# A change to a kernel

A Trainium2 kernel in raw Bass. Each change is traced through the code before it is run; then its result is given, and at the end why.

## The inputs

The reference program's inputs, by name, type and shape:

~~~text
x: float32 [64, 128, 64]
adj: float32 [64, 128, 128]
L0_gnn_W1: float32 [150, 64]
L0_gnn_b1: float32 [64]
L0_gnn_W2: float32 [64, 64]
L0_gnn_b2: float32 [64]
L1_gnn_weight: float32 [4, 1, 64, 64]
L1_gnn_bias: float32 [1, 1, 64]
~~~

## The kernel

This version passes the check below. Parts that the changes do not touch are left out, as marked.

~~~python
import numpy as np
import concourse.bass as bass
from concourse import mybir
from contextlib import ExitStack
B, N, F = 64, 128, 64
NRBF = 150
LOG2 = float(np.log(2.0))
EPS = 1e-5
TILES = N // 2
OCT = 8
OCTETS = TILES // OCT
CAPS = [56, 38, 34, 30, 28, 26, 24, 24, 24, 22, 22, 22, 20, 20, 20, 18,
        20, 18, 18, 18, 18, 18, 16, 16, 18, 18, 16, 16, 16, 16, 16, 16,
        16, 16, 16, 14, 14, 14, 14, 14, 14, 14, 14, 14, 14, 14, 14, 14,
        14, 14, 14, 14, 14, 14, 14, 12, 14, 14, 14, 14, 14, 14, 14, 12]
GROUPS = B // 8
SLOTMAX = 64
ORDER = [3, 2, 4, 5, 6, 7, 1, 0]
LEVELS = []
ITEMS = 0
assert ORDER[-1] == 0
for o in ORDER:
    caps = CAPS[OCT * o:OCT * o + OCT]
    for lev in [0] + list(range(1, caps[0] // 2))[::-1 if o == ORDER[-1] else 1]:
        live = sum(c > 2 * lev for c in caps)
        LEVELS.append((o, lev, live, ITEMS))
        ITEMS += live
UB = 8
BI = UB * OCT
NBLK = -(-ITEMS // BI)
assert ITEMS == NBLK * BI
UNITS = NBLK * UB
UC = OCT * 128
SORT_ROUNDS = [[(n, k, -(-CAPS[OCT * ORDER[n // OCT] + n % OCT] // 8))
# ... lines 35 to 37 left out
PARTS = 6
PROWS = UB * 2 * PARTS
ONES = 96
KROWS = ONES + 3
KCH = 3
DMAX = 3.0
ZMAX = 40.0
PMAX = 2.0 ** 60
GBLK = N // (2 * UB)
GSTEPS = UB
LTB = 16
GR = 8
OCTET_END = {o: max(at + live for p, _, live, at in LEVELS if p == o) for o in ORDER}
DZ_ALL = 8 + 3 + OCTETS
def runs_of_unit(q):
    out = []
    for o, lev, live, at in LEVELS:
        a, b = max(at, OCT * q), min(at + live, OCT * q + OCT)
        if a < b:
            out.append((a - OCT * q, b - a, OCT * o + a - at, lev == 0, o))
    return out
def build(nc, x, adj, W1, b1, W2, b2, WL, biasL, c_e, c_f, out):
    f32, bf16, i32 = mybir.dt.float32, mybir.dt.bfloat16, mybir.dt.int32
    ALU = mybir.AluOpType
    ACT = mybir.ActivationFunctionType
    AX = mybir.AxisListType
    ctx = ExitStack()
    with ctx:
        def sb(name, shape, dt=f32):
            return ctx.enter_context(nc.sbuf_tensor(name, shape, dt))
        def pb(name, shape, dt=f32):
            return ctx.enter_context(nc.psum_tensor(name, shape, dt))
        def sem(name):
            return ctx.enter_context(nc.semaphore(name))
        V = sb("V", [128, TILES, N])
        LT = sb("LT", [128, B, N])
        PR = sb("PR", [128, TILES, 128])
        X = sb("X", [128, B, F])
        SRT = sb("SRT", [128, TILES, SLOTMAX])
        D = sb("D", [128, NBLK * BI, 2])
        BUF = sb("BUF", [128, 2, OCT, UB * 2 * PARTS], bf16)
        PT = sb("PT", [128, 2, UC], bf16)
        r1 = sb("r1", [128, BI, 2])
        dd = sb("dd", [128, BI, 2])
        dl = sb("dl", [128, BI, 2])
# ... lines 83 to 94 left out
        b1c = sb("b1c", [128, 1])
        b2c = sb("b2c", [128, 1])
        b2p = sb("b2p", [128, 1])
# ... lines 98 to 100 left out
        diag = sb("diag", [64, 64])
        C1 = sb("C1", [128, F])
# ... lines 103 to 109 left out
        zc = sb("zc", [128, 8])
# ... lines 111 to 116 left out
        def small(buf, k, n=1):
            piece = buf[:, 512 * k:512 * (k + n)]
            return piece.rearrange("p (n b c) -> p n b c", n=n, b=GR) if n > 1 else \
                piece.rearrange("p (b c) -> p b c", b=GR)
# ... lines 121 to 134 left out
        E = ce[:, :].bitcast(bf16).rearrange("p (c u m) -> p c u m", c=KCH, u=UB)
        kbias = cf[:, 0:1]
        ident = cf[:, 1:129]
        fold2 = cf[:, 129:193]
        ncap = cf[:, 193:321]
        e0, t0, h0, tq, phi0 = (cols[:, n:n + 1] for n in range(5))
        adj_o = adj.rearrange("b (o r i) j -> b o r i j", r=OCT, i=2)
        VG = PR[:, 0:OCT, :]
        LNP = V[:, :, :].rearrange("p a n -> p (a n)").rearrange("p (b i) -> p b i", b=B)
# ... lines 144 to 147 left out
        PTP = PTPf[:, :].bitcast(bf16)
        PM = pb("PM", [128, 512])
        QF = Z0[:, :].rearrange("p (b a c) -> p b a c", b=GR, a=2)
        QT = Z1[:, 0:512].rearrange("p (b i) -> p b i", b=GR // 2)
# ... lines 152 to 154 left out
        QO = PM[:, :].rearrange("p (b c) -> p b c", b=GR)
        names = """s_adjv s_adjn s_x s_cst s_w s_zero s_ones s_ident s_setA s_setP s_setD
                   s_arg s_e s_z1 s_t s_h s_z2 s_y s_p s_run s_mx s_mr s_sorted s_gath s_split
                   s_gp s_ptt s_pt s_deg s_d s_stage s_ltt s_ltev s_lt s_chk s_flp s_fl
                   s_lnp s_fold s_v s_ln s_x1 s_xt s_xte s_b3 s_b3e s_b2 s_b2e s_b1 s_b1e s_o s_fin s_out
                   s_rs s_gx s_ch s_gch s_hf s_u1 s_u1b s_xbp s_sq1 s_sq2 s_vs1 s_vs2 s_rs1 s_rs2 s_xc1 s_xc2 s_q3 s_b3c s_b2c s_wl2 s_l2 s_l1 s_l0 s_b2v s_b1v s_sf s_rdy s_wl s_dz g_load g_d g_split g_tr g_pt g_arg g_e g_z g_zb g_sp g_ab g_t g_l g_h g_acc g_ch g_parts s_parts g_done
                   s_vs s_b3h s_xb s_op""".split()
        S = {n: sem(n) for n in names}
        s_adjv = [sem(f"s_adjv{k}") for k in range(OCTETS)]
        s_adjn = [sem(f"s_adjn{k}") for k in range(8)]
        block = ctx.enter_context(nc.Block())
        @block.sync
        def _(sp):
            def rows(n):
                for i2 in range(2):
                    src = adj_o[:, ORDER[n], :, i2, :]
                    sp.dma_start(V[64 * i2:64 * i2 + 64, OCT * ORDER[n]:OCT * ORDER[n] + OCT, :], src)\
                        .then_inc(s_adjv[n], 16)
            rows(0)
            sp.dma_start(cf[:, :], c_f).then_inc(S["s_cst"], 16)
            sp.dma_start(ce[0:KROWS, 0:UB * 128], c_e[:, 0:UB * 128]).then_inc(S["s_cst"], 16)
            sp.wait_ge(S["s_zero"], 1)
            for a in range(2):
                sp.dma_start(w1bd[64 * a:64 * a + 64, 0, 64 * a:64 * a + 64], W1[0:64, :]).then_inc(S["s_w"], 16)
                sp.dma_start(w2bd[64 * a:64 * a + 64, 64 * a:64 * a + 64], W2).then_inc(S["s_w"], 16)
                sp.dma_start(b1c[64 * a:64 * a + 64, :], b1.rearrange("(f a) -> f a", a=1)).then_inc(S["s_w"], 16)
                sp.dma_start(b2c[64 * a:64 * a + 64, :], b2.rearrange("(f a) -> f a", a=1)).then_inc(S["s_w"], 16)
            for n in range(1, OCTETS):
                rows(n)
            for g in range(8):
                sp.dma_start(LT[:, 8 * g:8 * g + 8, :], adj[8 * g:8 * g + 8, :, :].rearrange("b i j -> i b j"))\
                    .then_inc(s_adjn[g], 16)
            sp.dma_start(X[:, :, :], x.rearrange("b i c -> i b c")).then_inc(S["s_x"], 16)
            for a in range(2):
                sp.dma_start(wl[64 * a:64 * a + 64, :, 64 * a:64 * a + 64], WL.rearrange("k a c o -> (a c) k o"))\
                    .then_inc(S["s_wl"], 16)
                for c in range(1, KCH):
                    k = min(64, NRBF - 64 * c)
                    sp.dma_start(w1bd[64 * a:64 * a + k, c, 64 * a:64 * a + 64], W1[64 * c:64 * c + k, :])\
                        .then_inc(S["s_wl"], 16)
            sp.dma_start(biasr[:, :], biasL.rearrange("a b o -> (a b) o").broadcast_to([128, F]))\
                .then_inc(S["s_wl"], 16)
            sp.dma_start(ce[0:KROWS, UB * 128:], c_e[:, UB * 128:]).then_inc(S["s_wl"], 16)
            sp.wait_ge(S["s_fl"], 1)
            general = sp.value_load(flag[0:1, 0:1])
            with sp.If(general != 0):
                with sp.Fori(0, OCTETS) as o:
                    sp.wait_ge(S["g_acc"], GSTEPS * GBLK * o + 1)
                    for i2 in range(2):
                        sp.dma_start(VG[64 * i2:64 * i2 + 64, :, :], adj_o[:, o, :, i2, :])\
                            .then_inc(S["g_load"], 16)
            for g in range(8):
                sp.wait_ge(S["s_fin"], g + 1)
                sp.dma_start(out[8 * g:8 * g + 8, :, :].rearrange("b i c -> i b c"), X[:, 8 * g:8 * g + 8, :])\
                    .then_inc(S["s_out"], 16)
            sp.wait_ge(S["s_out"], 8 * 16)
        @block.scalar
        def _(act):
            act.preload_act_table_set("natural_log_exp_and_others")
            act.wait_ge(S["s_cst"], 32)
            act.wait_ge(S["s_w"], 8 * 16)
            nc.scalar.activation(e0, kbias, ACT.Exp).then_inc(S["s_setA"], 1)
            act.wait_ge(S["s_setP"], 3)
            nc.scalar.activation(t0, PM[:, 2:3], ACT.Exp, bias=b1c[:, :]).then_inc(S["s_setA"], 1)
            act.wait_ge(S["s_setA"], 2)
            nc.scalar.activation(h0, t0, ACT.Ln, bias=1.0).then_inc(S["s_setA"], 1)
            act.wait_ge(S["s_setP"], 4)
            act.wait_ge(S["s_setD"], 3)
            nc.scalar.activation(tq, PM[:, 3:4], ACT.Exp, bias=b2p[:, :]).then_inc(S["s_setA"], 1)
            act.wait_ge(S["s_setA"], 4)
            nc.scalar.activation(phi0, tq, ACT.Ln, bias=1.0).then_inc(S["s_setA"], 1)
            def exp_rbf(q, k):
                act.wait_ge(S["s_arg"], q + 1)
                nc.scalar.activation(e[:, k, :], Z0[:, :], ACT.Exp).then_inc(S["s_e"], 1)
            def exp_z1(q, k):
                act.wait_ge(S["s_z1"], q + 1)
                act.wait_ge(S["s_h"], q) if not isinstance(q, int) or q else None
                nc.scalar.activation(t[:, :], Z1[:, :], ACT.Exp, bias=b1c[:, :]).then_inc(S["s_t"], 1)
            def ln_z1(q, k):
                act.wait_ge(S["s_t"], q + 1)
                nc.scalar.activation(h[:, k, :], t[:, :], ACT.Ln, bias=1.0).then_inc(S["s_h"], 1)
            def exp_z2(q, k, wait=True):
                act.wait_ge(S["s_z2"], q + 1)
                if wait:
                    act.wait_ge(S["s_p"], q - 1)
                nc.scalar.activation(y[:, k, :], Z2[:, :], ACT.Exp, bias=b2p[:, :]).then_inc(S["s_y"], 1)
            for q in range(4):
                exp_rbf(q, q % 2)
                if q >= 1:
                    exp_z1(q - 1, (q - 1) % 2)
                if q >= 3:
                    exp_z2(q - 3, (q - 3) % 2, wait=False)
                if q >= 1:
                    ln_z1(q - 1, (q - 1) % 2)
            exp_rbf(4, 0)
            exp_z1(3, 1)
            exp_z2(1, 1, wait=False)
# ... lines 252 to 262 left out
            def logs(o):
                act.wait_ge(S["s_p"], -(-OCTET_END[o] // OCT))
                nc.scalar.activation(LNP.rearrange("p b (t i) -> p t i b", i=2)[:, OCT * o:OCT * o + OCT],
                                     PR[:, OCT * o:OCT * o + OCT, :].rearrange("p t (i b) -> p t i b", i=2),
                                     ACT.Ln).then_inc(S["s_lnp"], 1)
            for k in range(2):
                q = UNITS - 2 + k
# ... lines 270 to 285 left out
            with act.If(general != 0):
                with act.Fori(0, OCTETS * GBLK * GSTEPS) as m:
                    for c in range(KCH):
                        act.wait_ge(S["g_arg"], KCH * m + c + 1)
                        nc.scalar.activation(e[:, 0, :], Z0[:, :], ACT.Exp).then_inc(S["g_e"], 1)
                    for layer in range(2):
                        act.wait_ge(S["g_ab"], 2 * m + layer + 1)
                        nc.scalar.activation(t[:, :], y[:, 0, :], ACT.Exp, scale=-1.0).then_inc(S["g_t"], 1)
                        act.wait_ge(S["g_t"], 2 * m + layer + 1)
                        nc.scalar.activation(h[:, 1, :], t[:, :], ACT.Ln, bias=1.0).then_inc(S["g_l"], 1)
                act.wait_ge(S["g_done"], 1)
            act.wait_ge(S["s_fl"], 1)
            def copy_x1t(g):
                act.wait_ge(S["s_xt"], g + 1)
                nc.scalar.activation(x1t[:, g % 2, :, :], QT, ACT.Copy).then_inc(S["s_xte"], 1)
            def copy_half(g):
                act.wait_ge(S["s_fold"], g + 1)
                if g >= 1:
                    act.wait_ge(S["s_u1"], g)
                nc.scalar.activation(half, QF[:, :, 0, :], ACT.Copy).then_inc(S["s_hf"], 1)
            def copy_b3(g):
                act.wait_ge(S["s_q3"], g + 1)
                if g >= 2:
                    act.wait_ge(S["s_b1v"], g - 1)
                nc.scalar.activation(b3s[:, g % 2, :, :], Q3, ACT.Copy).then_inc(S["s_b3c"], 1)
            def squares1(g):
                act.wait_ge(S["s_xc1"], g + 1)
                if g >= 1:
                    act.wait_ge(S["s_vs1"], g)
                nc.scalar.activation(sq1, xc1, ACT.Square).then_inc(S["s_sq1"], 1)
            def copy_b2(g):
                act.wait_ge(S["s_l2"], g + 1)
                if g >= 2:
                    act.wait_ge(S["s_xb"], g - 1)
                nc.scalar.activation(b2s[:, g % 2, :, :], Q2, ACT.Copy).then_inc(S["s_b2c"], 1)
            def squares2(g):
                act.wait_ge(S["s_xc2"], g + 1)
                if g >= 1:
                    act.wait_ge(S["s_vs2"], g)
                nc.scalar.activation(sq2, xc2, ACT.Square).then_inc(S["s_sq2"], 1)
# ... lines 326 to 344 left out
                    copy_b2(g)
                squares2(g - 1)
        @block.tensor
        def _(pe):
            def mm(o, w, r, start=True, stop=True):
                return nc.tensor.matmul(o, w, r, start=start, stop=stop)
            def setup():
                pe.wait_ge(S["s_w"], 8 * 16)
                pe.wait_ge(S["s_setD"], 2)
                mm(PM[:, 0:1], w2bd[:, :], nl2[:, :]).then_inc(S["s_setP"], 1)
                mm(PM[:, 1:2], w1abs[:, :], onec[:, :]).then_inc(S["s_setP"], 1)
                pe.wait_ge(S["s_setA"], 1)
                pe.wait_ge(S["s_setD"], 4)
                mm(PM[:, 2:3], w1bd[:, 0, :], e0).then_inc(S["s_setP"], 1)
                pe.wait_ge(S["s_setA"], 3)
                mm(PM[:, 3:4], w2bd[:, :], h0).then_inc(S["s_setP"], 1)
                pe.wait_ge(S["s_setD"], 5)
                mm(PM[:, 64:128], ncap[0:64, :], diag[:, :]).then_inc(S["s_setP"], 1)
            def args(q, u, k, first=False):
                if not first:
                    pe.wait_ge(S["s_e"], q)
                for c in range(2):
                    last = mm(Z0[:, 512 * c:512 * c + 512], E[0:KROWS, 0, u, :],
                              PT[0:KROWS, k, 512 * c:512 * c + 512])
                last.then_inc(S["s_arg"], 1)
            def layer1(q, u):
                pe.wait_ge(S["s_e"], q + 1)
                pe.wait_ge(S["s_t"], q)
                for c in range(2):
                    last = mm(Z1[:, 512 * c:512 * c + 512], w1bd[:, 0, :], e[:, u % 2, 512 * c:512 * c + 512])
                last.then_inc(S["s_z1"], 1)
            def layer2(q, u):
                pe.wait_ge(S["s_h"], q + 1)
                pe.wait_ge(S["s_y"], q)
                for c in range(2):
                    last = mm(Z2[:, 512 * c:512 * c + 512], w2bd[:, :], h[:, u % 2, 512 * c:512 * c + 512])
                last.then_inc(S["s_z2"], 1)
            def transpose_block(bk, k):
                pe.wait_ge(S["s_split"], bk + 1)
                for r in range(OCT):
                    last = nc.tensor.transpose(PTP[0:PROWS, 128 * r:128 * r + 128], BUF[:, k, r, :], identb[:, :])
                last.then_inc(S["s_ptt"], 1)
            def transpose_lap(n, k):
                pe.wait_ge(S["s_stage"], n + 1)
                pe.wait_ge(S["s_ltev"], n)
                for g in range(4):
                    last = nc.tensor.transpose(PM[:, 128 * g:128 * g + 128], stage[:, k, g, :], ident)
                last.then_inc(S["s_ltt"], 1)
            setup()
            pe.wait_ge(S["s_ident"], 2)
            pe.wait_ge(S["s_ones"], 1)
            transpose_block(0, 0)
            pe.wait_ge(S["s_pt"], 1)
            args(0, 0, 0, first=True)
            def block_body(bk, k, first=False, last=False, lap=True):
                for u in range(UB):
                    q = UB * bk + u
                    if lap and u in (3, 7):
                        transpose_lap(2 * (bk - 1) + (u == 7), int(u == 7))
                    if u == 4 and not last:
                        transpose_block(bk + 1, 1 - k)
                    if u < UB - 1:
                        args(q + 1, u + 1, k)
                    elif not last:
                        pe.wait_ge(S["s_pt"], bk + 2)
                        args(q + 1, 0, 1 - k)
                    layer1(q, u)
                    if not (first and u < 2):
                        layer2(q - 2, u)
            block_body(0, 0, first=True, lap=False)
            pe.wait_ge(S["s_setD"], 6)
            for bk in range(1, NBLK):
                block_body(bk, bk % 2, last=bk == NBLK - 1)
            layer2(UNITS - 2, 0)
            layer2(UNITS - 1, 1)
            pe.wait_ge(S["s_chk"], 1)
            mm(PM[0:1, 0:1], flagc[:, 7:8], onec[:, :]).then_inc(S["s_flp"], 1)
            pe.wait_ge(S["s_lnp"], OCTETS)
            pe.wait_ge(S["s_lt"], LTB)
# ... lines 424 to 426 left out
            with pe.If(general != 0):
                with pe.Fori(0, OCTETS * GBLK) as n:
                    pe.wait_ge(S["g_split"], n + 1)
                    for r in range(OCT):
                        last = nc.tensor.transpose(PTP[0:PROWS, 128 * r:128 * r + 128], BUF[:, 0, r, :], identb[:, :])
# ... lines 432 to 453 left out
            def fold(g):
                if g >= 1:
                    pe.wait_ge(S["s_hf"], g)
                    pe.wait_ge(S["s_sf"], g)
                for b in range(GR):
                    last = nc.tensor.transpose(QF[:, b, :, :].rearrange("p a c -> p (a c)"), LNP[:, GR * g + b, :],
                                               ident)
                last.then_inc(S["s_fold"], 1)
            def term(o, g, w, what):
                for b in range(0, GR, 2):
                    last = mm(o[:, b:b + 2, :], x1t[:, g % 2, b // 2, :], wl[:, w, :], stop=what is None)
                    if what is not None:
                        mm(o[:, b, :], LT[:, GR * g + b, :], what[:, b, :], start=False, stop=False)
                        last = mm(o[:, b + 1, :], LT[:, GR * g + b + 1, :], what[:, b + 1, :], start=False)
                return last
            def transpose_x1(g):
                pe.wait_ge(S["s_x1"], g + 1)
                for b in range(0, GR, 2):
                    last = nc.tensor.transpose(QT[:, b // 2, :],
                                               x1s[:, g % 2, b:b + 2, :].rearrange("p b c -> p (b c)"), ident)
                last.then_inc(S["s_xt"], 1)
            def make_b3(g):
                pe.wait_ge(S["s_xte"], g + 1)
                term(Q3, g, 3, None).then_inc(S["s_q3"], 1)
            def make_b2(g):
                pe.wait_ge(S["s_b3c"], g + 1)
                term(Q2, g, 2, b3s[:, g % 2, :, :]).then_inc(S["s_l2"], 1)
            def make_b1(g):
                pe.wait_ge(S["s_b2c"], g + 1)
                term(Q1, g, 1, b2s[:, g % 2, :, :]).then_inc(S["s_l1"], 1)
            def make_result(g):
                pe.wait_ge(S["s_b1v"], g + 1)
                if g >= 1:
                    pe.wait_ge(S["s_o"], g)
                term(QO, g, 0, b1s).then_inc(S["s_l0"], 1)
# ... lines 489 to 508 left out
        def _(dve):
            V_ = nc.vector
            chain = [0]
            def link(ins):
                chain[0] += 1
                ins.then_inc(S["s_ch"], 1)
                dve.wait_ge(S["s_ch"], chain[0])
            V_.memset(nl2[:, :], -LOG2)
            V_.memset(onec[:, :], 1.0).then_inc(S["s_setD"], 1)
            def sort_round(first, k, rounds):
                if first % OCT == 0 and k == 0:
                    dve.wait_ge(s_adjv[first // OCT], 32)
                pair = [OCT * ORDER[n // OCT] + n % OCT for n in (first, first + 1)]
                for a in pair:
                    last = V_.max(SRT[:, a, 8 * k:8 * k + 8], V[:, a, :])
                if k == rounds - 1:
                    last.then_inc(S["s_sorted"], 1)
                else:
                    link(last)
                    for a in pair:
                        mr = V_.match_replace(V[:, a, :], SRT[:, a, 8 * k:8 * k + 8], V[:, a, :], 0.0)
                    link(mr)
            for step in SORT_ROUNDS[0]:
                sort_round(*step)
            dve.wait_ge(S["s_cst"], 32)
            V_.tensor_copy(identb[:, :], ident).then_inc(S["s_ident"], 1)
            V_.tensor_scalar(ident2[:, :], ident, 2.0, None, ALU.mult).then_inc(S["s_ident"], 1)
            dve.wait_ge(S["s_w"], 8 * 16)
            V_.scalar_tensor_tensor(w1abs[:, :], w1bd[:, 0, :], -1.0, w1bd[:, 0, :], ALU.mult, ALU.max)\
                .then_inc(S["s_setD"], 1)
            V_.memset(PT[ONES:KROWS, :, :], 1.0).then_inc(S["s_ones"], 1)
            dve.wait_ge(S["s_setP"], 2)
            V_.tensor_tensor(b2p[:, :], PM[:, 0:1], b2c[:, :], ALU.add).then_inc(S["s_setD"], 1)
            link(V_.scalar_tensor_tensor(zc[:, 0:1], b1c[:, :], -1.0, b1c[:, :], ALU.mult, ALU.max))
            V_.tensor_tensor(zc[:, 1:2], PM[:, 1:2], zc[:, 0:1], ALU.add).then_inc(S["s_setD"], 1)
            dve.wait_ge(S["s_setA"], 5)
            V_.tensor_scalar(diag[:, :], ident[0:64, 0:64], phi0[0:64, :], None, ALU.mult).then_inc(S["s_setD"], 1)
            dve.wait_ge(S["s_setP"], 5)
            V_.tensor_scalar(C1[:, :], PM[:, 64:128], 1.0 - N * LOG2, None, ALU.add).then_inc(S["s_setD"], 1)
            def evac_block(bk):
                dve.wait_ge(S["s_ptt"], bk + 1)
                if bk >= 2:
                    dve.wait_ge(S["s_arg"], UB * (bk - 1))
                V_.tensor_copy(PT[0:PROWS, bk % 2, :], PTP[0:PROWS, :]).then_inc(S["s_pt"], 1)
            def evac_lap(n):
                dve.wait_ge(S["s_ltt"], n + 1)
                dve.wait_ge(S["s_d"], 1 + n // 8)
                V_.tensor_tensor(LT[:, 4 * n:4 * n + 4, :], PM[:, :].rearrange("p (g i) -> p g i", g=4),
                                 dinv[:, 4 * n:4 * n + 4].unsqueeze(2).broadcast_to([128, 4, 128]), ALU.mult)\
                    .then_inc(S["s_ltev"], 1)
            counts = [0]
            def after_count():
                if counts[0]:
                    dve.wait_ge(S["s_dz"], counts[0])
                counts[0] += 1
            def kept_checks():
                dve.wait_ge(S["s_gath"], 1)
                for n in range(2):
                    at = NBLK * BI // 2 * n
                    after_count()
                    V_.tensor_scalar(junk[:, 0:NBLK * BI],
                                     D[:, at:at + NBLK * BI // 2, :].rearrange("p f s -> p (f s)"),
                                     0.0, 0.0, ALU.is_equal, ALU.add, accum_out=okz[:, 8 + n:9 + n])\
                        .then_inc(S["s_dz"], 1)
                after_count()
                V_.tensor_reduce(flagc[:, 0:1], D[:, :, :], AX.XY, ALU.max).then_inc(S["s_dz"], 1)
            def products_check(o):
                after_count()
                V_.tensor_scalar(junk[:, :], PR[:, OCT * o:OCT * o + OCT, :].rearrange("p t m -> p (t m)"), PMAX,
                                 0.0, ALU.is_le, ALU.add, accum_out=okc[:, o:o + 1]).then_inc(S["s_dz"], 1)
            def check_all_but_last():
                dve.wait_ge(S["s_dz"], DZ_ALL - 1)
                V_.tensor_reduce(flagc[:, 1:2], okz[:, 0:8], AX.X, ALU.add)
                V_.tensor_reduce(flagc[:, 2:3], okz[:, 8:10], AX.X, ALU.add)
                link(V_.tensor_reduce(zc[:, 2:3], okc[:, 1:OCTETS], AX.X, ALU.add))
                link(V_.tensor_tensor(flagc[:, 3:4], flagc[:, 2:3], flagc[:, 1:2], ALU.subtract))
                link(V_.tensor_tensor(flagc[:, 5:6], flagc[:, 3:4], zc[:, 2:3], ALU.subtract))
                link(V_.tensor_scalar(flagc[:, 4:5], flagc[:, 0:1], DMAX, None, ALU.is_le))
                link(V_.scalar_tensor_tensor(flagc[:, 6:7], zc[:, 1:2], ZMAX, flagc[:, 4:5], ALU.is_le, ALU.add))
                link(V_.tensor_tensor(flagc[:, 5:6], flagc[:, 5:6], flagc[:, 6:7], ALU.subtract))
                link(V_.tensor_scalar(flagc[:, 5:6], flagc[:, 5:6],
                                      float(2 + OCTETS * UC + B * N - 2 * NBLK * BI), None, ALU.add))
            evac_block(0)
            for step in SORT_ROUNDS[1]:
                sort_round(*step)
            runs_done = 0
            for bk in range(NBLK):
                for u in range(UB):
                    q = UB * bk + u
                    if u == 2 and bk + 1 < NBLK:
                        evac_block(bk + 1)
                    if bk == 0:
                        dve.wait_ge(s_adjn[u], 16)
                        V_.tensor_reduce(deg[:, 8 * u:8 * u + 8], LT[:, 8 * u:8 * u + 8, :], AX.X, ALU.add)\
                            .then_inc(S["s_deg"], 1)
                    if bk == 1:
                        after_count()
                        V_.tensor_scalar(junk[:, :], LT[:, 8 * u:8 * u + 8, :].rearrange("p b j -> p (b j)"), 0.0,
                                         0.0, ALU.is_equal, ALU.add, accum_out=okz[:, u:u + 1]).then_inc(S["s_dz"], 1)
                    if bk >= 1 and u in (2, 6):
                        evac_lap(2 * (bk - 1) + (u == 6))
                    if q == UNITS - 8:
                        dve.wait_ge(S["s_wl"], 8 * 16)
                        V_.tensor_scalar(wl[:, 0, :], wl[:, 0, :], 2.0, None, ALU.mult).then_inc(S["s_wl2"], 1)
                    if q == UNITS - 6:
                        kept_checks()
# ... lines 615 to 639 left out
            dve.wait_ge(S["s_flp"], 1)
            V_.tensor_copy(flag[:, :], PM[0:1, 0:1]).then_inc(S["s_fl"], 1)
            dve.wait_ge(S["s_fl"], 1)
            general = dve.value_load(flag[0:1, 0:1])
            with dve.If(general != 0):
                dve.wait_ge(S["s_lnp"], OCTETS)
                V_.memset(V[:, :, :], 0.0).then_inc(S["g_acc"], 1)
                with dve.Fori(0, OCTETS) as o:
                    with dve.Fori(0, GBLK) as c:
# ... lines 649 to 653 left out
                        dve.wait_ge(S["g_tr"], n + 1)
                        V_.tensor_copy(PT[0:PROWS, 0, :], PTP[0:PROWS, :]).then_inc(S["g_pt"], 1)
                        with dve.Fori(0, GSTEPS) as u:
                            m = GSTEPS * n + u
# ... lines 658 to 672 left out
                            V_.tensor_tensor(sums, sums, h[:, 0, :].rearrange("p (i b) -> p i b", b=B), ALU.add)\
                                .then_inc(S["g_acc"], 1)
                V_.memset(C1[:, :], 1.0 - N * LOG2).then_inc(S["g_done"], 1)
                dve.wait_ge(S["g_done"], 1)
            wide = [128, GR, F]
            def centre(src, dst, k):
                link(V_.tensor_reduce(sm[:, k, :], src, AX.X, ALU.add))
                return V_.scalar_tensor_tensor(dst, sm[:, k, :].unsqueeze(2).broadcast_to(wide), -1.0 / F, src,
                                               ALU.mult, ALU.add)
            def start1(g):
                dve.wait_ge(S["s_u1"], g + 1)
                if g >= 1:
                    dve.wait_ge(S["s_xc1"], g)
                V_.tensor_tensor(v, QF[:, :, 1, :], v2, ALU.add).then_inc(S["s_sf"], 1)
                dve.wait_ge(S["s_sf"], g + 1)
                link(V_.tensor_tensor(v, v, X[:, GR * g:GR * g + GR, :], ALU.mult))
                if g >= 1:
                    dve.wait_ge(S["s_x1"], g)
                centre(v, xc1, 0).then_inc(S["s_xc1"], 1)
            dve.wait_ge(S["s_x"], 16)
            for g in range(-2, GROUPS + 2):
                if 0 <= g + 1 < GROUPS:
                    dve.wait_ge(S["s_sq1"], g + 2)
                    V_.tensor_reduce(vs[:, 0, :], sq1, AX.X, ALU.add).then_inc(S["s_vs1"], 1)
                if 0 <= g - 2 < GROUPS:
                    dve.wait_ge(S["s_sq2"], g - 1)
                    V_.tensor_reduce(vs[:, 1, :], sq2, AX.X, ALU.add).then_inc(S["s_vs2"], 1)
                if 0 <= g - 1 < GROUPS:
                    dve.wait_ge(S["s_l1"], g)
                    V_.tensor_tensor(b1s, Q1, b3s[:, (g - 1) % 2, :, :], ALU.subtract).then_inc(S["s_b1v"], 1)
                if 0 <= g + 1 < GROUPS:
                    dve.wait_ge(S["s_rs1"], g + 2)
                    if g + 1 >= 2:
                        dve.wait_ge(S["s_xbp"], g)
                    V_.tensor_tensor(x1s[:, (g + 1) % 2, :, :], xc1, rs[:, 0, :].unsqueeze(2).broadcast_to(wide),
                                     ALU.mult).then_inc(S["s_x1"], 1)
                if g + 2 < GROUPS:
                    start1(g + 2)
                if 0 <= g - 2 < GROUPS:
                    dve.wait_ge(S["s_rs2"], g - 1)
                    V_.tensor_tensor(X[:, GR * (g - 2):GR * (g - 1), :], xc2,
                                     rs[:, 1, :].unsqueeze(2).broadcast_to(wide), ALU.mult).then_inc(S["s_fin"], 1)
                if 0 <= g - 1 < GROUPS:
                    dve.wait_ge(S["s_l0"], g)
# ... lines 717 to 726 left out
        def _(pool):
            G = nc.gpsimd
            G.memset(w1bd[:, :, :], 0.0)
            G.memset(w2bd[:, :], 0.0)
            G.memset(wl[:, :, :], 0.0)
            G.memset(mhalf[:, :], -0.5).then_inc(S["s_zero"], 1)
            chain = [0]
            def link(ins):
                chain[0] += 1
                ins.then_inc(S["s_gch"], 1)
                pool.wait_ge(S["s_gch"], chain[0])
            def gather(bk):
                for o, lev, live, at in LEVELS:
                    if BI * bk <= at < BI * bk + BI:
                        pool.wait_ge(S["s_sorted"], OCT // 2 * (ORDER.index(o) + 1))
                        last = G.tensor_copy(D[:, at:at + live, :],
                                             SRT[:, OCT * o:OCT * o + live, 2 * lev:2 * lev + 2])
                return last
            def block_views(k, first):
                shape = "p (u r) s -> p u r s"
                return (BUF[:, k, :, :].rearrange("p r (u a s) -> p a u r s", u=UB, a=PARTS),
                        D[:, first:first + BI, :].rearrange(shape, u=UB), dd[:, :, :].rearrange(shape, u=UB),
                        r1[:, :, :].rearrange(shape, u=UB), dl[:, :, :].rearrange(shape, u=UB))
            def first_parts(part, dist, square, rest, rest2):
                G.tensor_tensor(square, dist, dist, ALU.mult)
                G.tensor_copy(part[:, 0], dist)
                return G.tensor_tensor(part[:, 3], dist, dist, ALU.mult)
            def second_parts(part, dist, square, rest, rest2):
                G.tensor_tensor(rest, dist, part[:, 0], ALU.subtract)
                G.tensor_tensor(part[:, 1], dist, part[:, 0], ALU.subtract)
                G.tensor_tensor(rest2, square, part[:, 3], ALU.subtract)
                return G.tensor_tensor(part[:, 4], square, part[:, 3], ALU.subtract)
            def third_parts(part, dist, square, rest, rest2):
                G.tensor_tensor(part[:, 2], rest, part[:, 1], ALU.subtract)
                return G.tensor_tensor(part[:, 5], rest2, part[:, 4], ALU.subtract)
            def split(bk):
                if bk >= 2:
                    pool.wait_ge(S["s_ptt"], bk - 1)
                if bk:
                    pool.wait_ge(S["s_split"], bk)
                views = block_views(bk % 2, BI * bk)
                first_parts(*views).then_inc(S["s_parts"], 1)
                pool.wait_ge(S["s_parts"], 2 * bk + 1)
                second_parts(*views).then_inc(S["s_parts"], 1)
                pool.wait_ge(S["s_parts"], 2 * bk + 2)
                third_parts(*views).then_inc(S["s_split"], 1)
            def scale_rows(n):
                if n >= 2:
                    pool.wait_ge(S["s_ltt"], n - 1)
                G.tensor_tensor(stage[:, n % 2, :, :], LT[:, 4 * n:4 * n + 4, :],
                                dinv2[:, 4 * n:4 * n + 4].unsqueeze(2).broadcast_to([128, 4, 128]), ALU.mult)\
                    .then_inc(S["s_stage"], 1)
            def add_diagonal(n):
                if n:
                    pool.wait_ge(S["s_lt"], n)
                link(G.tensor_tensor(ie[:, :, :], ident2[:, :].unsqueeze(1).broadcast_to([128, 4, 128]),
                                     enz[:, 4 * n:4 * n + 4].unsqueeze(2).broadcast_to([128, 4, 128]), ALU.mult))
                pool.wait_ge(S["s_ltev"], n + 1)
                G.tensor_tensor(LT[:, 4 * n:4 * n + 4, :], LT[:, 4 * n:4 * n + 4, :], ie[:, :, :], ALU.add)\
                    .then_inc(S["s_lt"], 1)
            def degree_roots(n):
                pool.wait_ge(S["s_deg"], 4 * n + 4)
                c = slice(32 * n, 32 * n + 32)
                G.tensor_scalar(enz[:, c], deg[:, c], 0.0, None, ALU.is_equal)
                G.tensor_scalar(dinv2[:, c], deg[:, c], 0.0, None, ALU.is_gt)
                link(G.tensor_scalar(dinv[:, c], deg[:, c], 1.2e-38, None, ALU.max))
                link(G.tensor_tensor(dinv[:, c], dinv[:, c], mhalf[:, c], ALU.pow))
                link(G.tensor_scalar(enz[:, c], enz[:, c], -1.0, 1.0, ALU.mult, ALU.add))
                link(G.tensor_tensor(dinv[:, c], dinv[:, c], dinv2[:, c], ALU.mult))
                G.tensor_scalar(dinv2[:, c], dinv[:, c], -2.0, None, ALU.mult).then_inc(S["s_d"], 1)
                pool.wait_ge(S["s_d"], n + 1)
            link(gather(0))
            split(0)
            link(gather(1))
            split(1)
            pool.wait_ge(S["s_ident"], 2)
            degree_roots(0)
            link(gather(2))
            split(2)
            scale_rows(0)
            scale_rows(1)
            degree_roots(1)
            for bk in range(2, NBLK + 2):
                if bk + 1 < NBLK:
                    link(gather(bk + 1))
                    if bk + 1 == NBLK - 1:
                        G.sem_inc(S["s_gath"], 1)
                    split(bk + 1)
                if bk < NBLK:
                    scale_rows(2 * bk - 2)
                    scale_rows(2 * bk - 1)
                if 2 * bk - 3 < LTB:
                    add_diagonal(2 * bk - 4)
                    add_diagonal(2 * bk - 3)
            pool.wait_ge(S["s_fl"], 1)
            general = pool.value_load(flag[0:1, 0:1])
            with pool.If(general != 0):
                with pool.Fori(0, OCTETS * GBLK) as n:
                    pool.wait_ge(S["g_d"], n + 1)
                    views = block_views(0, 0)
                    first_parts(*views).then_inc(S["g_parts"], 1)
                    pool.wait_ge(S["g_parts"], 2 * n + 1)
                    second_parts(*views).then_inc(S["g_parts"], 1)
                    pool.wait_ge(S["g_parts"], 2 * n + 2)
                    third_parts(*views).then_inc(S["g_split"], 1)
                pool.wait_ge(S["g_done"], 1)
            def root(n, k, ready, done):
                pool.wait_ge(ready, n)
                link(G.tensor_scalar(rs[:, k, :], vs[:, k, :], 1.0 / F, EPS, ALU.mult, ALU.add))
                G.tensor_tensor(rs[:, k, :], rs[:, k, :], mhalf[:, 0:GR], ALU.pow).then_inc(done, 1)
            def half_sums(g):
                pool.wait_ge(S["s_hf"], g + 1)
                if g >= 1:
                    pool.wait_ge(S["s_sf"], g)
                G.tensor_tensor(v2, half, C1[:, :].unsqueeze(1).broadcast_to([128, GR, F]), ALU.add)\
                    .then_inc(S["s_u1"], 1)
            for g in range(-2, GROUPS + 2):
# ... lines 844 to 848 left out
                if 0 <= g - 1 < GROUPS:
                    pool.wait_ge(S["s_b2c"], g)
                    pool.wait_ge(S["s_xbp"], g)
                    G.tensor_tensor(xb[:, 1 - k, :, :], xb[:, 1 - k, :, :], b2s[:, 1 - k, :, :], ALU.subtract)\
                        .then_inc(S["s_xb"], 1)
                if 0 <= g - 2 < GROUPS:
                    root(g - 1, 1, S["s_vs2"], S["s_rs2"])
                if 0 <= g < GROUPS:
                    pool.wait_ge(S["s_x1"], g + 1)
                    if g >= 2:
                        pool.wait_ge(S["s_o"], g - 1)
                    G.tensor_tensor(xb[:, k, :, :], x1s[:, k, :, :],
                                    biasr[:, :].unsqueeze(1).broadcast_to([128, GR, F]), ALU.add)\
                        .then_inc(S["s_xbp"], 1)
def _bf16_bits(a):
    b = np.ascontiguousarray(a, np.float32).view(np.uint32).astype(np.uint64)
    return ((b + 0x7fff + ((b >> 16) & 1)) >> 16).astype(np.uint16)
# ... lines 866 to 872 left out
    rest = np.broadcast_to((-0.1 * k.astype(np.float64) ** 2)[:, None, None, :], (KCH, UB, 2, 64))
# ... lines 874 to 876 left out
        rest = rest - (bits[ONES + n].astype(np.uint32) << 16).view(np.float32)
# ... lines 878 to 883 left out
def kernel(x, adj, L0_gnn_W1, L0_gnn_b1, L0_gnn_W2, L0_gnn_b2, L1_gnn_weight, L1_gnn_bias):
# ... lines 885 to 889 left out
    for name, a in (("x", x), ("adj", adj), ("W1", L0_gnn_W1), ("b1", L0_gnn_b1), ("W2", L0_gnn_W2),
# ... lines 891 to 893 left out
        args.append(nc.dram_tensor(f"in_{name}", a.shape, mybir.dt.from_np(a.dtype), kind="ExternalInput").ap())
    out = nc.dram_tensor("out_y", (B, N, F), mybir.dt.float32, kind="ExternalOutput").ap()
# ... lines 896 to 899 left out
~~~

## The check

Each version is built for the chip and then run in the instruction-level simulator with its race detector on. The run must end, and the outputs must be finite and agree with the reference within bounds. A version can fail by a data race, a semaphore race, a deadlock, NaN or inf, wrong values, a read of memory that it has not written, or a refusal by the build. The simulator fills memory that was never written with NaN and refuses most reads of bytes that still belong to an earlier tile.

## Change 1, to the kernel above

~~~diff
--- before.py
+++ after.py
@@ -163,6 +163,30 @@
         s_adjv = [sem(f"s_adjv{k}") for k in range(OCTETS)]
         s_adjn = [sem(f"s_adjn{k}") for k in range(8)]
         block = ctx.enter_context(nc.Block())
+        def gather(engine, eng, bk):
+            for o, lev, live, at in LEVELS:
+                if BI * bk <= at < BI * bk + BI:
+                    engine.wait_ge(S["s_sorted"], OCT // 2 * (ORDER.index(o) + 1))
+                    last = eng.tensor_copy(D[:, at:at + live, :],
+                                           SRT[:, OCT * o:OCT * o + live, 2 * lev:2 * lev + 2])
+            return last
+        def block_views(k, first):
+            shape = "p (u r) s -> p u r s"
+            return (BUF[:, k, :, :].rearrange("p r (u a s) -> p a u r s", u=UB, a=PARTS),
+                    D[:, first:first + BI, :].rearrange(shape, u=UB), dd[:, :, :].rearrange(shape, u=UB),
+                    r1[:, :, :].rearrange(shape, u=UB), dl[:, :, :].rearrange(shape, u=UB))
+        def first_parts(eng, part, dist, square, rest, rest2):
+            eng.tensor_tensor(square, dist, dist, ALU.mult)
+            eng.tensor_copy(part[:, 0], dist)
+            return eng.tensor_tensor(part[:, 3], dist, dist, ALU.mult)
+        def second_parts(eng, part, dist, square, rest, rest2):
+            eng.tensor_tensor(rest, dist, part[:, 0], ALU.subtract)
+            eng.tensor_tensor(part[:, 1], dist, part[:, 0], ALU.subtract)
+            eng.tensor_tensor(rest2, square, part[:, 3], ALU.subtract)
+            return eng.tensor_tensor(part[:, 4], square, part[:, 3], ALU.subtract)
+        def third_parts(eng, part, dist, square, rest, rest2):
+            eng.tensor_tensor(part[:, 2], rest, part[:, 1], ALU.subtract)
+            return eng.tensor_tensor(part[:, 5], rest2, part[:, 4], ALU.subtract)
         @block.sync
         def _(sp):
             def rows(n):
@@ -214,15 +238,17 @@
             act.wait_ge(S["s_cst"], 32)
             act.wait_ge(S["s_w"], 8 * 16)
             nc.scalar.activation(e0, kbias, ACT.Exp).then_inc(S["s_setA"], 1)
-            act.wait_ge(S["s_setP"], 3)
-            nc.scalar.activation(t0, PM[:, 2:3], ACT.Exp, bias=b1c[:, :]).then_inc(S["s_setA"], 1)
-            act.wait_ge(S["s_setA"], 2)
-            nc.scalar.activation(h0, t0, ACT.Ln, bias=1.0).then_inc(S["s_setA"], 1)
-            act.wait_ge(S["s_setP"], 4)
-            act.wait_ge(S["s_setD"], 3)
-            nc.scalar.activation(tq, PM[:, 3:4], ACT.Exp, bias=b2p[:, :]).then_inc(S["s_setA"], 1)
-            act.wait_ge(S["s_setA"], 4)
-            nc.scalar.activation(phi0, tq, ACT.Ln, bias=1.0).then_inc(S["s_setA"], 1)
+            def setup_layer1():
+                act.wait_ge(S["s_setP"], 3)
+                nc.scalar.activation(t0, PM[:, 2:3], ACT.Exp, bias=b1c[:, :]).then_inc(S["s_setA"], 1)
+                act.wait_ge(S["s_setA"], 2)
+                nc.scalar.activation(h0, t0, ACT.Ln, bias=1.0).then_inc(S["s_setA"], 1)
+            def setup_layer2():
+                act.wait_ge(S["s_setP"], 4)
+                act.wait_ge(S["s_setD"], 3)
+                nc.scalar.activation(tq, PM[:, 3:4], ACT.Exp, bias=b2p[:, :]).then_inc(S["s_setA"], 1)
+                act.wait_ge(S["s_setA"], 4)
+                nc.scalar.activation(phi0, tq, ACT.Ln, bias=1.0).then_inc(S["s_setA"], 1)
             def exp_rbf(q, k):
                 act.wait_ge(S["s_arg"], q + 1)
                 nc.scalar.activation(e[:, k, :], Z0[:, :], ACT.Exp).then_inc(S["s_e"], 1)
@@ -240,8 +266,12 @@
                 nc.scalar.activation(y[:, k, :], Z2[:, :], ACT.Exp, bias=b2p[:, :]).then_inc(S["s_y"], 1)
             for q in range(4):
                 exp_rbf(q, q % 2)
+                if q == 0:
+                    setup_layer1()
                 if q >= 1:
                     exp_z1(q - 1, (q - 1) % 2)
+                if q == 1:
+                    setup_layer2()
                 if q >= 3:
                     exp_z2(q - 3, (q - 3) % 2, wait=False)
                 if q >= 1:
@@ -348,16 +378,19 @@
         def _(pe):
             def mm(o, w, r, start=True, stop=True):
                 return nc.tensor.matmul(o, w, r, start=start, stop=stop)
-            def setup():
+            def setup_bounds():
                 pe.wait_ge(S["s_w"], 8 * 16)
                 pe.wait_ge(S["s_setD"], 2)
                 mm(PM[:, 0:1], w2bd[:, :], nl2[:, :]).then_inc(S["s_setP"], 1)
                 mm(PM[:, 1:2], w1abs[:, :], onec[:, :]).then_inc(S["s_setP"], 1)
+            def setup_layer1():
                 pe.wait_ge(S["s_setA"], 1)
                 pe.wait_ge(S["s_setD"], 4)
                 mm(PM[:, 2:3], w1bd[:, 0, :], e0).then_inc(S["s_setP"], 1)
+            def setup_layer2():
                 pe.wait_ge(S["s_setA"], 3)
                 mm(PM[:, 3:4], w2bd[:, :], h0).then_inc(S["s_setP"], 1)
+            def setup_counts():
                 pe.wait_ge(S["s_setD"], 5)
                 mm(PM[:, 64:128], ncap[0:64, :], diag[:, :]).then_inc(S["s_setP"], 1)
             def args(q, u, k, first=False):
@@ -390,12 +423,13 @@
                 for g in range(4):
                     last = nc.tensor.transpose(PM[:, 128 * g:128 * g + 128], stage[:, k, g, :], ident)
                 last.then_inc(S["s_ltt"], 1)
-            setup()
-            pe.wait_ge(S["s_ident"], 2)
+            pe.wait_ge(S["s_ident"], 1)
             pe.wait_ge(S["s_ones"], 1)
             transpose_block(0, 0)
+            setup_bounds()
             pe.wait_ge(S["s_pt"], 1)
             args(0, 0, 0, first=True)
+            setup_layer1()
             def block_body(bk, k, first=False, last=False, lap=True):
                 for u in range(UB):
                     q = UB * bk + u
@@ -409,6 +443,10 @@
                         pe.wait_ge(S["s_pt"], bk + 2)
                         args(q + 1, 0, 1 - k)
                     layer1(q, u)
+                    if first and u == 0:
+                        setup_layer2()
+                    if first and u == 2:
+                        setup_counts()
                     if not (first and u < 2):
                         layer2(q - 2, u)
             block_body(0, 0, first=True, lap=False)
@@ -530,21 +568,19 @@
                     link(mr)
             for step in SORT_ROUNDS[0]:
                 sort_round(*step)
+            link(gather(dve, V_, 0))
+            views = block_views(0, 0)
+            first_parts(V_, *views).then_inc(S["s_parts"], 1)
+            dve.wait_ge(S["s_parts"], 1)
+            second_parts(V_, *views).then_inc(S["s_parts"], 1)
             dve.wait_ge(S["s_cst"], 32)
             V_.tensor_copy(identb[:, :], ident).then_inc(S["s_ident"], 1)
+            dve.wait_ge(S["s_parts"], 2)
+            third_parts(V_, *views).then_inc(S["s_split"], 1)
             V_.tensor_scalar(ident2[:, :], ident, 2.0, None, ALU.mult).then_inc(S["s_ident"], 1)
             dve.wait_ge(S["s_w"], 8 * 16)
             V_.scalar_tensor_tensor(w1abs[:, :], w1bd[:, 0, :], -1.0, w1bd[:, 0, :], ALU.mult, ALU.max)\
                 .then_inc(S["s_setD"], 1)
-            V_.memset(PT[ONES:KROWS, :, :], 1.0).then_inc(S["s_ones"], 1)
-            dve.wait_ge(S["s_setP"], 2)
-            V_.tensor_tensor(b2p[:, :], PM[:, 0:1], b2c[:, :], ALU.add).then_inc(S["s_setD"], 1)
-            link(V_.scalar_tensor_tensor(zc[:, 0:1], b1c[:, :], -1.0, b1c[:, :], ALU.mult, ALU.max))
-            V_.tensor_tensor(zc[:, 1:2], PM[:, 1:2], zc[:, 0:1], ALU.add).then_inc(S["s_setD"], 1)
-            dve.wait_ge(S["s_setA"], 5)
-            V_.tensor_scalar(diag[:, :], ident[0:64, 0:64], phi0[0:64, :], None, ALU.mult).then_inc(S["s_setD"], 1)
-            dve.wait_ge(S["s_setP"], 5)
-            V_.tensor_scalar(C1[:, :], PM[:, 64:128], 1.0 - N * LOG2, None, ALU.add).then_inc(S["s_setD"], 1)
             def evac_block(bk):
                 dve.wait_ge(S["s_ptt"], bk + 1)
                 if bk >= 2:
@@ -589,8 +625,14 @@
                 link(V_.tensor_scalar(flagc[:, 5:6], flagc[:, 5:6],
                                       float(2 + OCTETS * UC + B * N - 2 * NBLK * BI), None, ALU.add))
             evac_block(0)
+            dve.wait_ge(S["s_setP"], 2)
+            V_.tensor_tensor(b2p[:, :], PM[:, 0:1], b2c[:, :], ALU.add).then_inc(S["s_setD"], 1)
+            link(V_.scalar_tensor_tensor(zc[:, 0:1], b1c[:, :], -1.0, b1c[:, :], ALU.mult, ALU.max))
+            V_.tensor_tensor(zc[:, 1:2], PM[:, 1:2], zc[:, 0:1], ALU.add).then_inc(S["s_setD"], 1)
             for step in SORT_ROUNDS[1]:
                 sort_round(*step)
+            dve.wait_ge(S["s_setA"], 5)
+            V_.tensor_scalar(diag[:, :], ident[0:64, 0:64], phi0[0:64, :], None, ALU.mult).then_inc(S["s_setD"], 1)
             runs_done = 0
             for bk in range(NBLK):
                 for u in range(UB):
@@ -605,6 +647,10 @@
                         after_count()
                         V_.tensor_scalar(junk[:, :], LT[:, 8 * u:8 * u + 8, :].rearrange("p b j -> p (b j)"), 0.0,
                                          0.0, ALU.is_equal, ALU.add, accum_out=okz[:, u:u + 1]).then_inc(S["s_dz"], 1)
+                    if q == 3:
+                        dve.wait_ge(S["s_setP"], 5)
+                        V_.tensor_scalar(C1[:, :], PM[:, 64:128], 1.0 - N * LOG2, None, ALU.add)\
+                            .then_inc(S["s_setD"], 1)
                     if bk >= 1 and u in (2, 6):
                         evac_lap(2 * (bk - 1) + (u == 6))
                     if q == UNITS - 8:
@@ -730,46 +776,24 @@
             G.memset(w2bd[:, :], 0.0)
             G.memset(wl[:, :, :], 0.0)
             G.memset(mhalf[:, :], -0.5).then_inc(S["s_zero"], 1)
+            pool.wait_ge(S["s_zero"], 1)
+            G.memset(PT[ONES:KROWS, :, :], 1.0).then_inc(S["s_ones"], 1)
+            pool.wait_ge(S["s_ones"], 1)
             chain = [0]
             def link(ins):
                 chain[0] += 1
                 ins.then_inc(S["s_gch"], 1)
                 pool.wait_ge(S["s_gch"], chain[0])
-            def gather(bk):
-                for o, lev, live, at in LEVELS:
-                    if BI * bk <= at < BI * bk + BI:
-                        pool.wait_ge(S["s_sorted"], OCT // 2 * (ORDER.index(o) + 1))
-                        last = G.tensor_copy(D[:, at:at + live, :],
-                                             SRT[:, OCT * o:OCT * o + live, 2 * lev:2 * lev + 2])
-                return last
-            def block_views(k, first):
-                shape = "p (u r) s -> p u r s"
-                return (BUF[:, k, :, :].rearrange("p r (u a s) -> p a u r s", u=UB, a=PARTS),
-                        D[:, first:first + BI, :].rearrange(shape, u=UB), dd[:, :, :].rearrange(shape, u=UB),
-                        r1[:, :, :].rearrange(shape, u=UB), dl[:, :, :].rearrange(shape, u=UB))
-            def first_parts(part, dist, square, rest, rest2):
-                G.tensor_tensor(square, dist, dist, ALU.mult)
-                G.tensor_copy(part[:, 0], dist)
-                return G.tensor_tensor(part[:, 3], dist, dist, ALU.mult)
-            def second_parts(part, dist, square, rest, rest2):
-                G.tensor_tensor(rest, dist, part[:, 0], ALU.subtract)
-                G.tensor_tensor(part[:, 1], dist, part[:, 0], ALU.subtract)
-                G.tensor_tensor(rest2, square, part[:, 3], ALU.subtract)
-                return G.tensor_tensor(part[:, 4], square, part[:, 3], ALU.subtract)
-            def third_parts(part, dist, square, rest, rest2):
-                G.tensor_tensor(part[:, 2], rest, part[:, 1], ALU.subtract)
-                return G.tensor_tensor(part[:, 5], rest2, part[:, 4], ALU.subtract)
             def split(bk):
                 if bk >= 2:
                     pool.wait_ge(S["s_ptt"], bk - 1)
-                if bk:
-                    pool.wait_ge(S["s_split"], bk)
+                pool.wait_ge(S["s_split"], bk)
                 views = block_views(bk % 2, BI * bk)
-                first_parts(*views).then_inc(S["s_parts"], 1)
+                first_parts(G, *views).then_inc(S["s_parts"], 1)
                 pool.wait_ge(S["s_parts"], 2 * bk + 1)
-                second_parts(*views).then_inc(S["s_parts"], 1)
+                second_parts(G, *views).then_inc(S["s_parts"], 1)
                 pool.wait_ge(S["s_parts"], 2 * bk + 2)
-                third_parts(*views).then_inc(S["s_split"], 1)
+                third_parts(G, *views).then_inc(S["s_split"], 1)
             def scale_rows(n):
                 if n >= 2:
                     pool.wait_ge(S["s_ltt"], n - 1)
@@ -795,20 +819,18 @@
                 link(G.tensor_tensor(dinv[:, c], dinv[:, c], dinv2[:, c], ALU.mult))
                 G.tensor_scalar(dinv2[:, c], dinv[:, c], -2.0, None, ALU.mult).then_inc(S["s_d"], 1)
                 pool.wait_ge(S["s_d"], n + 1)
-            link(gather(0))
-            split(0)
-            link(gather(1))
+            link(gather(pool, G, 1))
             split(1)
             pool.wait_ge(S["s_ident"], 2)
             degree_roots(0)
-            link(gather(2))
+            link(gather(pool, G, 2))
             split(2)
             scale_rows(0)
             scale_rows(1)
             degree_roots(1)
             for bk in range(2, NBLK + 2):
                 if bk + 1 < NBLK:
-                    link(gather(bk + 1))
+                    link(gather(pool, G, bk + 1))
                     if bk + 1 == NBLK - 1:
                         G.sem_inc(S["s_gath"], 1)
                     split(bk + 1)
@@ -824,11 +846,11 @@
                 with pool.Fori(0, OCTETS * GBLK) as n:
                     pool.wait_ge(S["g_d"], n + 1)
                     views = block_views(0, 0)
-                    first_parts(*views).then_inc(S["g_parts"], 1)
+                    first_parts(G, *views).then_inc(S["g_parts"], 1)
                     pool.wait_ge(S["g_parts"], 2 * n + 1)
-                    second_parts(*views).then_inc(S["g_parts"], 1)
+                    second_parts(G, *views).then_inc(S["g_parts"], 1)
                     pool.wait_ge(S["g_parts"], 2 * n + 2)
-                    third_parts(*views).then_inc(S["g_split"], 1)
+                    third_parts(G, *views).then_inc(S["g_split"], 1)
                 pool.wait_ge(S["g_done"], 1)
             def root(n, k, ready, done):
                 pool.wait_ge(ready, n)
~~~

### Trace

1. Hunks in order.
 - `gather`, `block_views` and the three `*_parts` move to block scope; `gather` and the `*_parts` take an engine. Buffers: D, SRT, BUF, dd, r1, dl.
 - ACT: setup splits into `setup_layer1` (after `exp_rbf(0)`) and `setup_layer2` (after `exp_z1(0)`). Touches PM, s_setP, s_setA, s_setD.
 - PE: setup splits into four pieces. `transpose_block(0)` goes first, and the s_ident wait drops from 2 to 1.
 - DVE: runs gather and split of block 0 itself (s_ch, s_parts, s_split). b2p and zc follow `evac_block(0)`, diag follows SORT_ROUNDS[1], and C1 goes to q == 3.
 - Pool: memset of `PT[ONES:KROWS]` with s_ones. Block 0's gather and split are gone, and `split` always waits s_split.

2. Does DVE's gather(0) cover block 0 and avoid waiting on unsorted data? ORDER[0] is 3, and octet 3 has caps 18,18,16,16,16,16,16,16. Levels 0 to 7 have 8 live each, at = 0..56, so they fill D[0:64]. Level 8 has live 2 and at = 64, in block 1. All eight copies wait `s_sorted >= 4`. SORT_ROUNDS is partly left out; in the passing code, however, `evac_block(0)` stood before SORT_ROUNDS[1] and depended on Pool's wait for 4, so SORT_ROUNDS[0] must deliver 4. The DVE wait is met by DVE's own earlier instructions.

3. Data through DVE: the last copy is linked on s_ch before `first_parts` reads D. `first_parts` ends with s_parts = 1, waited before r1 and BUF parts 1 and 4 are made. `second_parts` ends with s_parts = 2, waited before `third_parts`. The Trainium skill's page on VectorE says a same-engine read-after-write needs a semaphore. Each dependent group has one, on the last instruction of a group in an engine whose queue that skill's PSUM page calls strict FIFO.

4. Are the operands legal on DVE? `part[:, n]` has free dims u (step 12), r (step 96), s (step 1), so three free dims; D and dd views are contiguous. Everything is in SBUF, starting at partition 0. BUF is bf16 and the rest fp32, with the same rounding in principle as on Pool. No PSUM write is involved. The SRT copy has two free dims, 8 × 2.

5. Can two engines meet one count of s_parts or s_split? DVE raises s_parts to 1 and 2, then s_split to 1. Pool's first split is split(1), with `pool.wait_ge(S["s_split"], 1)` before its first increment. It then waits for s_parts 3 and 4 (2*bk+1, 2*bk+2). DVE's wait for 2 is passed before its `third_parts`, hence before s_split = 1. No mixed increments.
 The same wait orders dd, r1 and dl between DVE and Pool. split(2) reuses BUF[:, 0] after `s_ptt >= 1`.

6. Spill between blocks: gather(1) on Pool starts at D[64] (level 8 of octet 3), then octet 2 at 66..122, up to 130. DVE touches only D[0:64] there, so the writes are disjoint. Pool waits s_sorted 4 and then 8. The 8 comes from SORT_ROUNDS[1], after DVE's `evac_block(0)`, which no longer needs Pool's split.

7. PT rows 96 to 98: Pool writes them after s_zero and increments s_ones; PE waits `s_ones >= 1` before anything reads PT. DVE's evacuation writes 0:96 only. Pool to SBUF at start partition 96 is an SBUF write, with no PSUM involved.

8. s_ident at 1: DVE writes identb with increment 1 and ident2 with increment 2, in one FIFO. The printed PE code uses identb and ident, never ident2. ident and E come from cf and ce, and DVE's `s_cst >= 32` precedes the identb copy, so they are ordered too. Pool still waits for 2 before ident2 is used.

9. PM bank, a possible collision between PE, ACT and DVE. s_setD counts are: onec 1, w1abs 2, b2p 3, zc 4, diag 5, C1 6.
 - PE writes columns 0 and 1 (setP 2); DVE reads them, to setD 4.
 - PE writes column 2 only after setD 4; ACT reads it in t0, and h0 takes setA to 3.
 - PE writes column 3 after setA 3; ACT reads it to setA 4, phi0 is 5.
 - diag waits setA 5, giving setD 5, and PE writes 64:128 after that (setP 5).
 - DVE reads 64:128 for C1, setD 6. `pe.wait_ge(S["s_setD"], 6)` still stands before block 1's first `transpose_lap`, and block 0 has `lap=False`.
 Every neighbouring pair is ordered.

10. Deadlock over the first trips.
 - PE: split 1, ptt 1, setup_bounds with setD 2. DVE has given setD 2 before `evac_block(0)`.
 - DVE: ptt 1, pt 1, setP 2, setD 3 and 4.
 - PE: pt 1, arg 1; setup_layer1 needs setA 1 (ACT before the loop) and setD 4.
 - ACT: arg 1 gives e 1, then setP 3 gives setA 3.
 - PE u = 0: args(1) with e 1, layer1(0) with z1 1, then setup_layer2 with setA 3 gives setP 4.
 - ACT q = 1: arg 2, z1 1 gives t 1, then setP 4 and setD 3 give setA 5.
 - PE u = 1: e 2 and t 1 are both before or at that point.
 - DVE: SORT_ROUNDS[1], setA 5, setD 5.
 - PE u = 2: e 3, t 2 (ACT q = 2), then setD 5 gives setP 5, then layer2(0) on h 1.
 No cycle.

11. Does DVE's wait for setP 5 at q = 3 come behind something PE cannot give? At q = 2 `evac_block(1)` waits ptt 2, from PE at u = 4. That lies past setup_counts and needs split 2, which Pool makes after s_sorted 8, already given before the loop. PE does not need setD 6 until block 1. Args(8) needs pt 2, from that evacuation. DVE's left-out run lines at q = 0..2 could wait only on counts which PE and ACT reach without setD 6 if they concern early units; those lines are not printed.

12. Moved reads: exp_z2 reads b2p, first at ACT's q = 3, after setup_layer2's `s_setD >= 3`. b1c and b2c follow `s_w >= 128` on both readers. `zc[:, 1:2]` follows the link on zc[:, 0:1], and its checker is far later. C1 is read by Pool's half_sums after s_fl, which DVE raises after q = 3. The general branch passes `G` to each `*_parts` call, and block_views(0, 0) keeps its meaning.

13. Semaphore chain: `link` on DVE counts in program order, with the gather's link between sort links and the later ones. The Pool chain loses one count in Python as well as at run time.

14. Weighing: no fault follows from any printed line. The riskiest new access is Pool's reuse of dd, r1, dl and s_parts after DVE's split of block 0, closed by `pool.wait_ge(S["s_split"], bk)` with bk = 1. The next is the PM bank, closed by setD 4, setA 3, setD 5 and setD 6. The residue is the left-out DVE lines and three-dim operands on DVE. The forecast is a pass.

Verdict before the run: it passes the check (chance of passing: 88 in 100).

### Result

The version passed the check.

## Why change 1 passed

A near version failed with a data race:

~~~text
RaceCondition: Serialization hazard (Pool instruction with Q7 core 0 writing SBUF partitions 96-111 then Pool instruction with Q7 core 6 writing SBUF partitions 96-111): the earlier instruction is Pool instruction #9 and engine Pool is only synchronized with Pool instructions through #8 when the current instruction issues; two Q7 cores both reading, or both writing, the same 16 SBUF partitions at the same time can corrupt data and hang the Pool engine (seen on trn2 hardware). Make the Pool engine wait for the earlier instruction's completion before it issues the current one.
Earlier instruction:
[cut]
~~~

From that version to this one:

~~~diff
--- before.py
+++ after.py
@@ -779,4 +779,5 @@
             pool.wait_ge(S["s_zero"], 1)
             G.memset(PT[ONES:KROWS, :, :], 1.0).then_inc(S["s_ones"], 1)
+            pool.wait_ge(S["s_ones"], 1)
             chain = [0]
             def link(ins):
~~~

The change could most easily have broken where the memset of `PT[ONES:KROWS, :, :]` moves from DVE to Pool. It covers partitions 96 to 98. By the settled rule, cores are counted from the operand's start partition, so core 0 does this write. A Pool instruction starting at partition 0 reaches partitions 96 to 111 with core 6.

Two waits fence the memset. `pool.wait_ge(S["s_zero"], 1)` puts it behind the full-height memsets. The added `pool.wait_ge(S["s_ones"], 1)` holds the next Pool compute instruction until it has completed. The near version differs by that second line only. Its message says core 0 and then core 6 write partitions 96-111, with Pool synchronized only through #8 while the earlier instruction is #9. The pair is likely this memset and the first copy of `gather(pool, G, 1)`, since the message text is cut before it names the instructions. That copy's wait on `s_sorted` is met by DVE and says nothing about Pool's own memset.

The two writes hit different buffers, so this is no overlap of bytes. The deciding rule comes from the message: two cores must not write the same 16 partitions at once. The Trainium skill's GPSIMD page adds that consecutive Pool instructions are no barrier between cores. In the kernel before the change the memset ran on DVE, so no Pool core took part.

The trace in hindsight. The pass was forecast, but the risk that the near version exposes was not examined. Step 7 treats the moved memset as a question of who reads PT and of legality. It names `s_zero` and PE's wait on `s_ones`, but not Pool's own wait on `s_ones`, and does not test its Pool neighbours. Step 14 then ranks the reuse of dd, r1 and dl as riskiest.

Steps 2 and 6 rest on partly left-out SORT_ROUNDS, and step 11 on unprinted DVE run lines, which it says. The pass settles for the simulator the doubts on three-dim DVE operands and on those DVE lines; the chip was not run.

To carry over. When an instruction on a few partitions with a nonzero start moves to Pool, count its cores from that start and check that a wait on completion or an explicit drain separates it from the Pool instructions before and after it in which another core reads the same 16 partitions that it reads, or writes those that it writes, even in other buffers.
